# A change to a kernel

A Trainium2 kernel in raw Bass. Each change is traced through the code before it is run; then its result is given, and at the end why.

## The inputs

From the reference program:

~~~python
kernel_name = 'mk_xattn_ffn_d2_seqx_r8_51dac0'
~~~

The reference program's inputs, by name, type and shape:

~~~text
x: float32 [128, 64, 128]
ctx_1024: float32 [128, 64, 128]
L0_xattn_Wq: float32 [128, 128]
L0_xattn_bq: float32 [128]
L0_xattn_Wk: float32 [128, 128]
L0_xattn_bk: float32 [128]
L0_xattn_Wv: float32 [128, 128]
L0_xattn_bv: float32 [128]
L0_xattn_Wo: float32 [128, 128]
L0_xattn_bo: float32 [128]
L0_xattn_Wg: float32 [128, 1]
L0_xattn_ln_q_g: float32 [128]
L0_xattn_ln_q_b: float32 [128]
L0_xattn_ln_kv_g: float32 [128]
L0_xattn_ln_kv_b: float32 [128]
L0_xattn_ln_o_g: float32 [128]
L0_xattn_ln_o_b: float32 [128]
L0_ffn_w1_w: float32 [512, 128]
L0_ffn_w1_s: float32 [512]
L0_ffn_w2_w: float32 [512, 128]
L0_ffn_w2_s: float32 [512]
L0_ffn_h1_w: float32 [512, 512]
L0_ffn_h1_s: float32 [512]
L0_ffn_h2_w: float32 [512, 512]
L0_ffn_h2_s: float32 [512]
L0_ffn_w3_w: float32 [128, 512]
L0_ffn_w3_s: float32 [128]
L1_xattn_w_q: float32 [128, 128]
L1_xattn_b_q: float32 [128]
L1_xattn_w_k: float32 [128, 128]
L1_xattn_b_k: float32 [128]
L1_xattn_w_v: float32 [128, 128]
L1_xattn_b_v: float32 [128]
L1_xattn_w_o: float32 [128, 128]
L1_xattn_b_o: float32 [128]
L1_ffn_W1: float32 [128, 512]
L1_ffn_b1: float32 [512]
L1_ffn_W2: float32 [512, 128]
L1_ffn_b2: float32 [128]
~~~

## The kernel

This version passes the check below. Parts that the changes do not touch are left out, as marked.

~~~python
from contextlib import ExitStack
import concourse.bass as bass
from concourse import mybir
ALU = mybir.AluOpType
ACT = mybir.ActivationFunctionType
AX = mybir.AxisListType
F32 = mybir.dt.float32
F32R = mybir.dt.float32r
I32 = mybir.dt.int32
P = 128
EPS = 1e-5
HEADS = 16
# ... lines 13 to 16 left out
PAIR_COLS = 32
UNROLL = 4
def wait(eng, sem, count):
    if isinstance(count, int) and count <= 0:
        return
    eng.wait_ge(sem, count)
def span(i, width):
    return slice(i * width, (i + 1) * width) if isinstance(i, int) else bass.ds(i * width, width)
class Steps:
    def __init__(self, total, lead, lag, unroll):
        self.total, self.first, self.last, self.unroll = total, -lead, total + lag, unroll
        self.lo = -(-lag // unroll) * unroll
        self.hi = (total - lead) // unroll * unroll
    def run(self, eng, step):
        for j in range(self.first, self.lo):
            step(j, j % self.unroll)
        with eng.Fori(self.lo, self.hi, self.unroll) as base:
            for u in range(self.unroll):
                step(base + u, u)
        for j in range(self.hi, self.last):
            step(j, j % self.unroll)
    def on(self, i):
        return not isinstance(i, int) or 0 <= i < self.total
def column(a):
    return a.rearrange("(p a) -> p a", a=1)
def row_everywhere(a):
    return a.rearrange("(a n) -> a n", a=1).to_broadcast([P, P])
def prepare(nc, t, a):
    with ExitStack() as ctx:
        def sb(name, shape, dt=F32):
# ... lines 47 to 56 stand in the diff
        sums = sb("sums", [P, 4])
        vb = sb("vb", [P, 2])
        lo_top = sb("lo_top", [P, 1])
        vb_wide = sb("vb_wide", [P, 2, P])
# ... lines 61 to 67 stand in the diff
        v_zero = sem("v_zero")
        turned = sem("turned")
        hi_taken, lo_taken = sem("hi_taken"), sem("lo_taken")
        l1_taken = sem("l1_taken")
        lo_top_ready, lo_row_ready = sem("lo_top_ready"), sem("lo_row_ready")
# ... lines 73 to 100 stand in the diff
                         "L0_xattn_ln_kv_g", "L0_xattn_ln_kv_b", "L1_xattn_b_q", "L1_xattn_b_k", "L1_xattn_b_v"]
                for n, k in enumerate(names):
                    act.dma_start(cols[:, n:n + 1], column(a[k])).then_inc(ld_small, 16)
# ... lines 104 to 120 stand in the diff
                act.wait_ge(turned, 12)
                for n in (0, 1, 3):
                    act.activation(t.wa[:, 1, n, :], ps[:, 3, n * P:(n + 1) * P], ACT.Copy)
# ... lines 124 to 146 stand in the diff
                nc.gpsimd.affine_select(out=t.head_mask[:, :], in_=t.head_mask[:, :], compare_op=ALU.is_ge, fill=0.0,
                                        base=0, pattern=[[-HEAD_DIM, HEADS]], channel_multiplier=1).then_inc(consts_ready, 1)
# ... lines 149 to 171 stand in the diff
                    last = nc.tensor.transpose(ps[:, 3, r * P:(r + 1) * P], raw_l1[:, r, :], t.ident[:, :])
                last.then_inc(turned, 1)
                pe.wait_ge(lo_top_ready, 1)
                nc.tensor.transpose(ps_b[0:1, P:2 * P], lo_top[:, 0:1], t.ident[:, :]).then_inc(lo_row_ready, 1)
                pe.wait_ge(vb_ready, 1)
                nc.tensor.matmul(ps_r[:, 0, 0:P], vb_wide[:, 0, :], raw_l0[:, 3, :], start=True, stop=True)
                pe.wait_ge(l1_taken, 1)
                nc.tensor.matmul(ps_r[:, 1, 0:P], vb_wide[:, 1, :], t.wa[:, 1, 3, :], start=True, stop=True).then_inc(bias_row_ps, 1)
# ... lines 180 to 191 stand in the diff
                nc.vector.tensor_scalar(t.wa[:, 0, 2, :].rearrange(by_half[0], q=2, d=HEAD_DIM),
                                        raw_l0[:, 2, :].rearrange(by_half[1], q=2, d=HEAD_DIM), cols[:, 5:6], None, ALU.mult)
                nc.vector.tensor_copy(t.wa[:, 0, 3, :], raw_l0[:, 3, :])
                nc.vector.tensor_tensor(t.gate_w[:, :], cols[:, 10:11], cols[:, 3:4], ALU.mult)
                nc.vector.tensor_tensor_reduce(out=vb_wide[:, 0, :], in0=rows[:, 0, :], in1=rows[:, 1, :], scale=1.0, scalar=0.0,
                                               op0=ALU.mult, op1=ALU.add, accum_out=sums[:, 0:1]).then_inc(chain, 1)
                dve.wait_ge(chain, 1)
                nc.vector.tensor_scalar(t.gate_nb[:, :], sums[:, 0:1], -1.0, None, ALU.mult)
                dve.wait_ge(bias_ps, 1)
                nc.vector.tensor_tensor(sums[:, 1:2], ps_b[:, 0:1], cols[:, 0:1], ALU.add)
                nc.vector.tensor_tensor(t.qk_bias[:, 0, 1:2], ps_b[:, 1:2], cols[:, 1:2], ALU.add)
                nc.vector.tensor_tensor(vb[:, 0:1], ps_b[:, 2:3], cols[:, 2:3], ALU.add)
                nc.vector.tensor_copy(vb[:, 1:2], cols[:, 9:10])
                nc.vector.tensor_scalar(t.qk_bias[:, 1, 0:1], cols[:, 7:8], s, None, ALU.mult)
                nc.vector.tensor_copy(t.qk_bias[:, 1, 1:2], cols[:, 8:9]).then_inc(chain, 1)
                dve.wait_ge(chain, 2)
                nc.vector.tensor_scalar(t.qk_bias[:, 0, 0:1], sums[:, 1:2], s, None, ALU.mult)
                nc.vector.tensor_copy(vb_wide[:, :, :], vb[:, :].unsqueeze(2).to_broadcast([P, 2, P])).then_inc(vb_ready, 1)
                for g in range(11):
                    dve.wait_ge(hi_taken, g + 1)
# ... lines 212 to 218 stand in the diff
                nc.vector.tensor_reduce(out=lo_top[:, 0:1], in_=t.w_lo[:, :, :].rearrange("p g n -> p (g n)").bitcast(F32),
# ... lines 220 to 225 stand in the diff
                nc.vector.tensor_scalar(t.wa[:, 1, 0, :], t.wa[:, 1, 0, :], s, None, ALU.mult)
def attention(nc, t, layer):
    gated = layer == 0
    T = t.tiles
    steps = Steps(T, lead=5, lag=9, unroll=UNROLL)
    on = steps.on
    wq, wk, wv, wo = (t.wa[:, layer, n, :] for n in range(4))
    with ExitStack() as ctx:
        def sb(name, shape, dt=F32):
            return ctx.enter_context(nc.sbuf_tensor(f"{name}{layer}", shape, dt))
        def psum(name, n=1):
            return ctx.enter_context(nc.psum_tensor(f"{name}{layer}", [P, 512 * n], F32))
        def sem(name):
            return ctx.enter_context(nc.semaphore(f"{name}{layer}"))
        stats = sb("stats", [P, UNROLL, 2, 6])
        moments = sb("moments", [P, UNROLL, 2, 2])
        spread = sb("spread", [P, UNROLL, 3])
        rstd = sb("rstd", [P, UNROLL, 3])
        offset = sb("offset", [P, UNROLL, 2])
        normed = sb("normed", [P, UNROLL, 2, P])
        turned = sb("turned", [P, 2, 2, P])
        q_t = sb("q_t", [P, UNROLL, P])
        k_t = sb("k_t", [P, UNROLL, P])
        k_heads = sb("k_heads", [P, 2, HEADS, P])
        top = sb("top", [P, 2, HEADS])
        prob = sb("prob", [P, 2, HEADS * SEQ])
        prob_t = sb("prob_t", [P, 2, PAIRS, P])
        sums_t = sb("sums_t", [P, 2, 2, P])
        rden = sb("rden", [P, 2, PAIRS, 2])
        heads_out = sb("heads_out", [P, 2, P])
        out_t = sb("out_t", [P, 2, P])
        if gated:
# ... lines 258 to 302 left out
        closing_row = t.ln_o_b[:, :] if gated else t.bias_row[:, 1, :]
        NORMS = 2 if gated else 1
        def upto(count):
            return min(count, T) if isinstance(count, int) else count
        def rstd_step(j):
            return j + 6
        with nc.Block() as block:
            @block.tensor
            def _(pe):
                def step(j, u):
# ... lines 313 to 330 left out
                    if on(i):
# ... lines 332 to 334 left out
                        for half in range(2):
                            last = nc.tensor.transpose(ps_in[:, (2 + half) * P:(3 + half) * P], sums_t[:, s % 2, half, :], t.ident[:, :])
                        last.then_inc(sums_back, 1)
                    i, s = j + 3, (u + 3) % UNROLL
                    if on(i):
# ... lines 340 to 342 left out
                        for n in range(2):
                            last = nc.tensor.transpose(ps_in[:, n * P:(n + 1) * P], normed[:, s, n, :], t.ident[:, :])
                        last.then_inc(in_t_done, 1)
                    i, s = j - 4, u
                    if on(i):
# ... lines 348 to 350 left out
                        nc.tensor.transpose(ps_o[:, 2 * P:3 * P], heads_out[:, s % 2, :], t.ident[:, :]).then_inc(heads_t_done, 1)
                    i, s = j - 2, (u - 2) % UNROLL
                    if on(i):
                        wait(pe, prob_t_taken, i + 1)
                        wait(pe, sums_taken, i)
                        for b in range(PER_TILE):
                            for half in range(2):
                                for c in range(4):
                                    hp = 4 * half + c
                                    last = nc.tensor.matmul(
                                        ps_o[PAIR_COLS * c:PAIR_COLS * (c + 1), half * P + b * SEQ:half * P + (b + 1) * SEQ],
                                        t.v_by_pair[:, s, b * PAIRS + hp, :],
# ... lines 363 to 365 left out
                    if on(i):
                        wait(pe, exp_done, i + 1)
                        wait(pe, prob_t_taken, i)
                        for hp in range(PAIRS):
                            last = nc.tensor.transpose(ps_pt[:, hp * P:(hp + 1) * P],
                                                       prob[:, s % 2, hp * P:(hp + 1) * P], t.ident[:, :])
                        last.then_inc(prob_t_done, 1)
                    i, s = j + 2, (u + 2) % UNROLL
                    if on(i):
# ... lines 375 to 378 left out
                        for b in range(PER_TILE):
                            for h2 in range(2):
                                last = nc.tensor.matmul(
                                    ps_qkv[h2 * SEQ:(h2 + 1) * SEQ, 2 * P + b * SEQ:2 * P + (b + 1) * SEQ],
                                    turned[:, s % 2, 1, b * SEQ:(b + 1) * SEQ],
                                    wv[:, h2 * SEQ:(h2 + 1) * SEQ], start=True, stop=True)
                        if gated:
# ... lines 386 to 389 left out
            def _(act):
                def step(j, u):
                    i, s = j + 3, (u + 3) % UNROLL
                    if on(i):
                        wait(act, in_t_done, i + 1)
                        wait(act, qkv_done, i - 1)
                        nc.scalar.activation(turned[:, s % 2, :, :], ps_in[:, 0:2 * P].rearrange("p (n d) -> p n d", n=2),
                                             ACT.Copy).then_inc(in_t_taken, 1)
                    i, s = j - 4, u
                    if on(i):
# ... lines 400 to 402 left out
                        nc.scalar.activation(out_t[:, s % 2, :], ps_o[:, 2 * P:3 * P], ACT.Copy).then_inc(out_t_ready, 1)
                    i, s = j - 2, (u - 2) % UNROLL
                    if on(i):
                        wait(act, pv_done, i + 1)
                        wait(act, sums_back, i - 1)
                        nc.scalar.activation(sums_t[:, s % 2, :, :], ps_o[:, 0:2 * P].rearrange("p (n d) -> p n d", n=2),
                                             ACT.Copy).then_inc(sums_taken, 1)
                    i, s = j - 1, (u - 1) % UNROLL
                    if on(i):
                        wait(act, prob_t_done, i + 1)
                        wait(act, pv_done, i - 1)
                        nc.scalar.activation(prob_t[:, s % 2, :, :], ps_pt[:, :].rearrange("p (n d) -> p n d", n=PAIRS),
                                             ACT.Copy).then_inc(prob_t_taken, 1)
                    i, s = j + 2, (u + 2) % UNROLL
                    if on(i):
# ... lines 418 to 425 left out
                        for h2 in range(2):
                            rows = slice(h2 * SEQ, (h2 + 1) * SEQ)
                            last = nc.scalar.activation(
                                t.v_by_pair[rows, s, :, h2 * HEAD_DIM:(h2 + 1) * HEAD_DIM],
                                ps_qkv[rows, 2 * P:3 * P].rearrange("p (m d) -> p m d", d=HEAD_DIM), ACT.Copy)
                        if gated:
# ... lines 432 to 435 left out
                    if on(i):
                        wait(act, offset_ready, i + 1)
                        wait(act, in_t_done, i - 3)
                        src = (t.x[:, span(i, P)], t.ctx[:, span(i, P)])
# ... lines 440 to 442 left out
                        if not gated:
                            last = nc.scalar.activation(normed[:, s, 1, :], src[1], ACT.Copy)
# ... lines 445 to 450 left out
            def _(pool):
                def step(j, u):
# ... lines 453 to 461 left out
                    first, last = NORMS, 0
                    if on(i):
                        wait(pool, spread_ready, i + 1)
                        wait(pool, norm_ready, i - 3)
                        first, last = 0, NORMS
                    if gated and on(j - 7):
# ... lines 468 to 470 left out
                    if last:
                        nc.gpsimd.tensor_tensor(rstd[:, s, first:last], spread[:, s, first:last], t.minus_half[:, first:last],
# ... lines 473 to 478 left out
            def _(dve):
                def step(j, u):
# ... lines 481 to 486 left out
                    if gated and on(b):
                        wait(dve, y_done, b + 1)
                        wait(dve, x_done, b - 3)
                        nc.vector.tensor_tensor(y[:, sb_, :], ps_y[:, 0:P], t.bias_row[:, 0, :], ALU.add).then_inc(y_taken, 1)
                    if not gated and on(b):
                        wait(dve, y_done, b + 1)
                        wait(dve, biased, b + 1)
                        nc.vector.tensor_tensor(t.x[:, span(b, P)], ps_y[:, 0:P], t.x[:, span(b, P)], ALU.add).then_inc(y_taken, 1)
                    if on(c):
                        wait(dve, sums_back, c + 1)
                        wait(dve, in_t_taken, upto(j + 3))
                        nc.vector.reciprocal(rden[:, sc % 2, :, :], sums[:, :, 2 * HEAD_DIM:2 * HEAD_DIM + 2]).then_inc(rden_ready, 1)
                    if gated and on(b):
                        nc.vector.tensor_scalar(gate[:, sb_:sb_ + 1], gate_exp[:, span(b, 1)], 1.0, None, ALU.add).then_inc(y_chain, 1)
                        wait(dve, y_taken, b + 1)
                        nc.vector.bn_stats(y_stats[:, :], y[:, sb_, :]).then_inc(y_chain, 1)
                    if on(c):
                        wait(dve, rden_ready, c + 1)
                        wait(dve, heads_t_done, c - 1)
                        nc.vector.tensor_tensor(heads_out[:, sc % 2, :].rearrange("p (m h d) -> p m h d", h=2, d=HEAD_DIM),
                                                sums[:, :, 0:2 * HEAD_DIM].rearrange("p m (h d) -> p m h d", d=HEAD_DIM),
                                                rden[:, sc % 2, :, :].unsqueeze(3).to_broadcast([P, PAIRS, 2, HEAD_DIM]),
                                                ALU.mult).then_inc(heads_ready, 1)
                    if gated and on(b):
                        wait(dve, y_chain, 5 * b + 2)
                        nc.vector.reciprocal(gate[:, sb_:sb_ + 1], gate[:, sb_:sb_ + 1]).then_inc(y_chain, 1)
                        nc.vector.bn_aggr(y_moments[:, sb_, :], y_stats[:, :]).then_inc(y_chain, 1)
                    if gated and on(a):
                        wait(dve, rstd_ready, rstd_step(j - 1))
                        wait(dve, x_done, a)
                        nc.vector.tensor_tensor(y_scale[:, 0:1], rstd[:, sa, 2:3], gate[:, sa:sa + 1], ALU.mult)
                        nc.vector.scalar_tensor_tensor(out=y_gain[:, :], in0=y[:, sa, :], scalar=y_moments[:, sa, 0:1],
                                                       in1=t.ln_o_g[:, :], op0=ALU.subtract, op1=ALU.mult).then_inc(y2_chain, 1)
                    if gated and on(b):
# ... lines 521 to 526 stand in the diff
                            last = nc.vector.bn_stats(stats[:, sf, n, :], src[n])
                        last.then_inc(ln_chain, 1)
                    if gated and on(a):
                        wait(dve, y2_chain, a + 1)
                        wait(dve, biased, a + 1)
                        nc.vector.scalar_tensor_tensor(out=t.x[:, span(a, P)], in0=y_gain[:, :], scalar=y_scale[:, 0:1],
                                                       in1=t.x[:, span(a, P)], op0=ALU.mult, op1=ALU.add).then_inc(x_done, 1)
                    if gated and on(b):
                        wait(dve, y_chain, 5 * b + 5)
                        wait(dve, rstd_ready, rstd_step(j - 3))
                        nc.vector.tensor_scalar(spread[:, sb_, 2:3], y_tmp[:, sb_:sb_ + 1], EPS, None,
                                                ALU.add).then_inc(y_spread_ready, 1)
                    if on(k):
                        if on(f):
                            wait(dve, ln_chain, 2 * f + 1)
                            wait(dve, offset_ready, f - 3)
                        wait(dve, scores_done, k + 1)
                        nc.vector.tensor_reduce(out=top[:, u % 2, :], in_=ps_s[:, :].rearrange("p (h k) -> p h k", h=HEADS),
                                                op=ALU.max, axis=AX.X).then_inc(top_ready, 1)
                    if on(f):
                        if not on(k):
                            wait(dve, ln_chain, 2 * f + 1)
                            wait(dve, offset_ready, f - 3)
                        for n in range(NORMS):
                            last = nc.vector.bn_aggr(moments[:, sf, n, :], stats[:, sf, n, :])
                        last.then_inc(ln_chain, 1)
                    if on(j + 4):
                        wait(dve, rstd_ready, rstd_step(j - 1))
                        wait(dve, norm_ready, j + 1)
                        nc.vector.scalar_tensor_tensor(out=offset[:, u, 0:NORMS], in0=moments[:, u, 0:NORMS, 0], scalar=-1.0,
                                                       in1=rstd[:, u, 0:NORMS], op0=ALU.mult, op1=ALU.mult).then_inc(offset_ready, 1)
                    if on(f):
                        wait(dve, ln_chain, 2 * f + 2)
                        wait(dve, rstd_ready, rstd_step(j - 4))
                        if gated:
# ... lines 562 to 573 left out
def split_products(nc, out, w_hi, w_lo, x_hi, x_lo, first, last):
    if w_lo is not None:
        nc.tensor.matmul(out, w_lo, x_hi, start=first, stop=False)
    nc.tensor.matmul(out, w_hi, x_lo, start=first and w_lo is None, stop=False)
# ... lines 578 to 580 left out
def gated_feed_forward(nc, t):
    N = t.tiles // CHUNK_TILES
    steps = Steps(N, lead=2, lag=2, unroll=1)
    on = steps.on
    LEVELS = 3
    with ExitStack() as ctx:
        def sb(name, shape, dt=F32):
            return ctx.enter_context(nc.sbuf_tensor(f"g_{name}", shape, dt))
        def psum(name, n=1):
            return ctx.enter_context(nc.psum_tensor(f"g_{name}", [P, 512 * n], F32))
        def sem(name):
            return ctx.enter_context(nc.semaphore(f"g_{name}"))
# ... lines 593 to 603 left out
        ps = psum("ps", 6)
# ... lines 605 to 622 left out
        def bank(n):
            return ps[:, n * 512:(n + 1) * 512]
        def pair(o):
            return (4, 0, 2, 4)[o]
        with nc.Block() as block:
            @block.tensor
            def _(pe):
                def program(with_lo):
                    def w(g, cols):
                        return t.w_hi[:, g, cols], t.w_lo[:, g, cols] if with_lo else None
                    def turn_in(i):
                        if on(i):
                            wait(pe, norm_ready, i + 1)
                            wait(pe, x_lo_ready, i)
                            for k in range(CHUNK_TILES):
                                last = nc.tensor.transpose(ps_in[:, k * P:(k + 1) * P], normed[:, k, :], t.ident[:, :])
# ... lines 639 to 650 left out
                    def middle(i, level):
# ... lines 652 to 654 left out
                        for o in range(4):
                            if level == 1:
                                wait(pe, act_ready[2], 4 * (i - 1) + o + 1)
                            elif isinstance(i, int) and i + 1 >= N:
# ... lines 659 to 674 left out
                    def turn_back(i):
                        if on(i):
                            wait(pe, out_taken, i + 1)
                            for k in range(CHUNK_TILES):
                                last = nc.tensor.transpose(ps_out[:, k * P:(k + 1) * P], out_t[:, k * P:(k + 1) * P], t.ident[:, :])
# ... lines 680 to 695 left out
            def _(act):
                def hidden(i, level):
                    if not on(i):
                        return
                    for o in range(4):
                        wait(act, done[level], 4 * i + o + 1)
                        wait(act, lo_ready[level], 4 * i + o - 1)
                        if o < 2:
                            if level == 1:
                                wait(act, lo_ready[2], 4 * i)
                            elif isinstance(i, int) and i + 1 >= N:
# ... lines 707 to 712 left out
                def split_hi(i, level, o):
                    wait(act, act_ready[level], 4 * i + o + 1)
                    wait(act, *readers(i, level))
                    nc.scalar.activation(h_hi[level][:, o, :], h[:, o % 2, :], ACT.Copy).then_inc(hi_ready[level], 1)
                def readers(i, level):
                    if level == LEVELS - 1:
                        return out_done, i
                    return done[level + 1], 4 * i
                def take_in(i):
                    if on(i):
                        wait(act, in_t_done, i + 1)
                        wait(act, done[0], 4 * i)
                        nc.scalar.activation(x_hi[:, :], ps_in[:, :], ACT.Copy).then_inc(x_hi_ready, 1)
                def take_out(i):
                    if on(i):
                        wait(act, out_done, i + 1)
                        wait(act, back_done, i)
                        nc.scalar.activation(out_t[:, :], ps_out[:, :], ACT.Copy, scale=t.s3[:, 0:1]).then_inc(out_taken, 1)
                def silu_stage(i, after):
                    if not on(i):
                        take_out(after)
                        return
                    for o in range(4):
                        wait(act, done[0], 4 * i + o + 1)
                        wait(act, act_ready[0], 4 * i + o - 1)
                        nc.scalar.activation(silu[:, o % 2, :], bank(pair(o)), ACT.Silu,
                                             scale=t.s[:, 0, o:o + 1]).then_inc(silu_ready, 1)
                        if o > 0:
                            split_hi(i, 0, o - 1)
                        if o == 1:
                            take_out(after)
                    split_hi(i, 0, 3)
                def step(j, u):
                    take_in(j + 1)
# ... lines 747 to 752 stand in the diff
                def step(j, u):
                    if on(j + 2):
                        wait(pool, spread_ready, j + 3)
                        wait(pool, norm_ready, j + 2)
                        nc.gpsimd.tensor_tensor(rstd[:, :], spread[:, :], t.minus_half[:, 0:CHUNK_TILES], ALU.pow).then_inc(rstd_ready, 1)
                steps.run(pool, step)
            @block.vector
            def _(dve):
                def split_lo(i, level, o):
                    wait(dve, hi_ready[level], 4 * i + o + 1)
                    nc.vector.tensor_tensor(h_lo[level][:, o, :], h[:, o % 2, :], h_hi[level][:, o, :].bitcast(F32),
                                            ALU.subtract).then_inc(lo_ready[level], 1)
                def measure(i):
                    for k in range(CHUNK_TILES):
                        last = nc.vector.bn_stats(stats[:, k, :], t.x[:, span(i * CHUNK_TILES + k, P)])
                    last.then_inc(stats_chain, 1)
                    wait(dve, stats_chain, 2 * i + 1)
                def moments_of(i):
                    for k in range(CHUNK_TILES):
                        last = nc.vector.bn_aggr(moments[:, k, :], stats[:, k, :])
                    last.then_inc(stats_chain, 1)
                    wait(dve, stats_chain, 2 * i + 2)
                    wait(dve, rstd_ready, i)
                    nc.vector.tensor_scalar(spread[:, :], moments[:, :, 1], EPS, None, ALU.add).then_inc(spread_ready, 1)
                def normalise(i):
                    if not on(i):
                        return
                    wait(dve, rstd_ready, i + 1)
                    wait(dve, in_t_done, i)
                    for k in range(CHUNK_TILES):
# ... lines 783 to 789 left out
                        nc.vector.tensor_tensor(x_lo[:, :], ps_in[:, :], x_hi[:, :].bitcast(F32), ALU.subtract).then_inc(x_lo_ready, 1)
                def product_stage(i):
                    if not on(i):
                        return
                    for o in range(4):
                        wait(dve, silu_ready, 4 * i + o + 1)
                        wait(dve, *((lo_ready[0], 4 * i + o - 1) if o > 1 else (lo_ready[1], 4 * i)))
                        nc.vector.scalar_tensor_tensor(out=h[:, o % 2, :], in0=bank(pair(o) + 1), scalar=t.s[:, 1, o:o + 1],
                                                       in1=silu[:, o % 2, :], op0=ALU.mult, op1=ALU.mult).then_inc(act_ready[0], 1)
                        if o > 0:
                            split_lo(i, 0, o - 1)
                    split_lo(i, 0, 3)
                def residual(i):
                    if on(i):
                        wait(dve, back_done, i + 1)
                        nc.vector.tensor_tensor(t.x[:, span(i, CHUNK)], ps_out[:, :], t.x[:, span(i, CHUNK)], ALU.add).then_inc(x_done, 1)
                def step(j, u):
                    split_in(j + 1)
                    if on(j + 2):
                        measure(j + 2)
                    if on(j):
                        split_lo(j, 1, 0)
                    if on(j + 2):
                        moments_of(j + 2)
                    if on(j):
                        for o in range(1, 4):
                            split_lo(j, 1, o)
                    product_stage(j + 1)
                    residual(j - 1)
                    normalise(j + 2)
# ... lines 820 to 825 stand in the diff
    steps = Steps(N, lead=3, lag=3, unroll=2)
    on = steps.on
    with ExitStack() as ctx:
        def sb(name, shape, dt=F32):
            return ctx.enter_context(nc.sbuf_tensor(f"p_{name}", shape, dt))
        def psum(name, n=1):
            return ctx.enter_context(nc.psum_tensor(f"p_{name}", [P, 512 * n], F32))
        def sem(name):
            return ctx.enter_context(nc.semaphore(f"p_{name}"))
        stats = sb("stats", [P, 2, CHUNK_TILES, 6])
        moments = sb("moments", [P, 2, CHUNK_TILES, 2])
        spread = sb("spread", [P, 2, CHUNK_TILES])
        rstd = sb("rstd", [P, 2, CHUNK_TILES])
        normed = sb("normed", [P, 2, CHUNK_TILES, P])
        x_hi, x_lo = sb("x_hi", [P, 2, CHUNK], F32R), sb("x_lo", [P, 2, CHUNK], F32R)
        h = sb("h", [P, 4, CHUNK])
        h_hi, h_lo = sb("h_hi", [P, 2, 4, CHUNK], F32R), sb("h_lo", [P, 2, 4, CHUNK], F32R)
        out_t = sb("out_t", [P, 2, CHUNK])
        ps = psum("ps", 4)
        ps_in = psum("ps_in")
        ps_out = psum("ps_out", 2)
        ps_back = psum("ps_back")
        stats_chain = sem("stats_chain")
        spread_ready = sem("spread_ready")
        rstd_ready = sem("rstd_ready")
        norm_ready = sem("norm_ready")
        in_t_done = sem("in_t_done")
        x_hi_ready = sem("x_hi_ready")
        x_lo_ready = sem("x_lo_ready")
        up_done = sem("up_done")
# ... lines 856 to 865 left out
        with nc.Block() as block:
            @block.tensor
            def _(pe):
                def step(j, u):
                    if on(j):
                        wait(pe, x_lo_ready, j + 1)
                        for o in range(4):
                            cols = slice(o * P, (o + 1) * P)
                            wait(pe, h_ready, 4 * (j - 1) + o + 1)
                            last = split_products(nc, bank(ps, o), t.f1_hi[:, 0, cols], t.f1_lo[:, 0, cols],
# ... lines 876 to 878 left out
                    if on(i):
                        wait(pe, norm_ready, i + 1)
                        wait(pe, x_lo_ready, i)
                        for k in range(CHUNK_TILES):
                            last = nc.tensor.transpose(ps_in[:, k * P:(k + 1) * P], normed[:, s, k, :], t.ident[:, :])
                        last.then_inc(in_t_done, 1)
                    i, s = j - 1, 1 - u
                    if on(i):
                        wait(pe, lo_ready, 4 * i + 4)
                        wait(pe, out_taken, i - 1)
                        for c in range(4):
                            cols = slice(c * P, (c + 1) * P)
                            last = split_products(nc, bank(ps_out, s), t.f1_hi[:, 1, cols], t.f1_lo[:, 1, cols],
# ... lines 892 to 894 left out
                    if on(i):
                        wait(pe, out_taken, i + 1)
                        wait(pe, x_done, i)
                        for k in range(CHUNK_TILES):
                            last = nc.tensor.transpose(ps_back[:, k * P:(k + 1) * P], out_t[:, s, k * P:(k + 1) * P], t.ident[:, :])
# ... lines 900 to 902 left out
            def _(act):
                def step(j, u):
                    i, s = j - 2, u
                    if on(i):
                        wait(act, out_done, i + 1)
                        wait(act, back_done, i - 1)
                        nc.scalar.activation(out_t[:, s, :], bank(ps_out, s), ACT.Identity, bias=t.b2[:, 0:1]).then_inc(out_taken, 1)
                    if on(j):
                        wait(act, out_done, j - 1)
                    for o in range(5):
                        if on(j) and o < 4:
                            wait(act, up_done, 4 * j + o + 1)
                            wait(act, lo_ready, 4 * j + o - 3)
                            nc.scalar.activation(h[:, o, :], bank(ps, o), ACT.Relu, bias=t.b1[:, o:o + 1]).then_inc(h_ready, 1)
                        if on(j) and o > 0:
                            wait(act, h_ready, 4 * j + o)
                            nc.scalar.activation(h_hi[:, u, o - 1, :], h[:, o - 1, :], ACT.Copy).then_inc(hi_ready, 1)
                        i, s = j + 1, 1 - u
                        if on(i) and o == 2:
                            wait(act, in_t_done, i + 1)
                            wait(act, up_done, 4 * (i - 1))
                            nc.scalar.activation(x_hi[:, s, :], ps_in[:, :], ACT.Copy).then_inc(x_hi_ready, 1)
# ... lines 925 to 982 left out
            def _(sp):
                xs = t.x[:, :].rearrange("p (t d) -> p t d", d=P)
                with sp.Fori(0, N) as i:
                    wait(sp, x_done, i + 1)
                    sp.dma_start(t.out.rearrange("(t b) s d -> (b s) t d", b=PER_TILE)[:, bass.ds(i * CHUNK_TILES, CHUNK_TILES), :],
                                 xs[:, bass.ds(i * CHUNK_TILES, CHUNK_TILES), :]).then_inc(stored, 16)
                sp.wait_ge(stored, 16 * N)
class Tensors:
    pass
def two_layer_xattn_ffn(nc, a, out):
    with ExitStack() as ctx:
        def sb(name, shape, dt=F32):
            return ctx.enter_context(nc.sbuf_tensor(name, shape, dt))
        t = Tensors()
        t.out = out
        t.tiles = a["x"].shape[0] // PER_TILE
        t.x = sb("x_res", [P, t.tiles * P])
        t.ctx = sb("ctx_res", [P, t.tiles * P])
        t.ident = sb("ident", [P, P])
        t.head_mask = sb("head_mask", [P, HEADS])
        t.minus_half = sb("minus_half", [P, 4])
        t.v_by_pair = sb("v_by_pair", [P, UNROLL, PER_TILE * PAIRS, PAIR_COLS])
        t.wa = sb("wa", [P, 2, 4, P])
        t.qk_bias = sb("qk_bias", [P, 2, 2])
        t.bias_row = sb("bias_row", [P, 2, P])
        t.ln_o_g = sb("ln_o_g", [P, P])
        t.ln_o_b = sb("ln_o_b", [P, P])
        t.gate_w = sb("gate_w", [P, 1])
        t.gate_nb = sb("gate_nb", [P, 1])
        t.w_hi = sb("w_hi", [P, 11, 512], F32R)
        t.w_lo = sb("w_lo", [P, 11, 512], F32R)
# ... lines 1014 to 1019 stand in the diff
        t.b2 = sb("b2", [P, 1])
        prepare(nc, t, a)
        attention(nc, t, 0)
        gated_feed_forward(nc, t)
        attention(nc, t, 1)
        plain_feed_forward(nc, t)
def kernel(**inputs):
    import numpy as np
    import concourse.bacc as bacc
    from concourse.bass_utils import run_bass_kernel_spmd
    nc = bacc.Bacc("TRN2", target_bir_lowering=False, num_devices=1)
    arrays, args = {}, {}
    for name, value in inputs.items():
        array = np.ascontiguousarray(value)
        arrays[f"in_{name}"] = array
        args[name] = nc.dram_tensor(f"in_{name}", array.shape, mybir.dt.from_np(array.dtype), kind="ExternalInput").ap()
    x = inputs["x"]
    out = nc.dram_tensor("out_x", x.shape, F32, kind="ExternalOutput").ap()
    two_layer_xattn_ffn(nc, args, out)
    r = run_bass_kernel_spmd(nc, [arrays], core_ids=[0])
    return r.results[0]["out_x"]
~~~

## The check

Each version is built for the chip and then run in the instruction-level simulator with its race detector on. The run must end, and the outputs must be finite and agree with the reference within bounds. A version can fail by a data race, a semaphore race, a deadlock, NaN or inf, wrong values, a read of memory that it has not written, or a refusal by the build. The simulator fills memory that was never written with NaN and refuses most reads of bytes that still belong to an earlier tile.

## Change 1, to the kernel above

~~~diff
--- before.py
+++ after.py
@@ -47,10 +47,12 @@
             return ctx.enter_context(nc.sbuf_tensor(name, shape, dt))
         def sem(name):
             return ctx.enter_context(nc.semaphore(name))
-        raw = sb("raw_ffn0", [P, 11, 4, P])
+        raw_up = sb("raw_up", [P, 2, 4, P])
+        raw_mid = sb("raw_mid", [P, 2, 4, 512])
+        raw_down = sb("raw_down", [P, 512])
         raw_l1 = sb("raw_l1", [P, 4, P])
         raw_l0 = sb("raw_l0", [P, 4, P])
-        raw_w1 = sb("raw_w1", [P, 4, P])
+        raw_w1 = sb("raw_w1", [P, 512])
         raw_w2 = sb("raw_w2", [P, 4, P])
         cols = sb("cols", [P, 11])
         rows = sb("rows", [P, 2, P])
@@ -61,7 +63,8 @@
         ps = ctx.enter_context(nc.psum_tensor("prep_ps", [P, 4, 512], F32))
         ps_b = ctx.enter_context(nc.psum_tensor("prep_ps_b", [P, 512], F32))
         ps_r = ctx.enter_context(nc.psum_tensor("prep_ps_r", [P, 2, 512], F32))
-        ld_small, ld_l, ld_x, ld_c = sem("ld_small"), sem("ld_l"), sem("ld_x"), sem("ld_c")
+        ld_small, ld_rows = sem("ld_small"), sem("ld_rows")
+        ld_l, ld_l1 = sem("ld_l"), sem("ld_l1")
         ld_raw = [sem(f"ld_raw{g}") for g in range(5)]
         ld_w = sem("ld_w")
         ident_zero, ident_ready, consts_ready = sem("ident_zero"), sem("ident_ready"), sem("consts_ready")
@@ -73,28 +76,31 @@
         bias_ps, bias_row_ps = sem("bias_ps"), sem("bias_row_ps")
         vb_ready = sem("vb_ready")
         chain = sem("prep_chain")
-        scaled = sem("prep_scaled")
-        XQ = 4
-        NT = t.tiles // XQ
-        GROUPS = [("w1", 0), ("w2", 0)] + [("h1", c) for c in range(4)] + [("h2", c) for c in range(4)] + [("w3", 0)]
         with nc.Block() as block:
             @block.sync
             def _(sp):
-                sp.dma_start(raw_l0[:, 0, :], a["L0_xattn_Wq"]).then_inc(ld_l, 16)
-                sp.dma_start(raw_l0[:, 1, :], a["L0_xattn_Wk"]).then_inc(ld_l, 16)
-                sp.dma_start(raw_l0[:, 2, :], a["L0_xattn_Wv"]).then_inc(ld_l, 16)
-                sp.dma_start(raw_l0[:, 3, :], a["L0_xattn_Wo"]).then_inc(ld_l, 16)
-                for n, k in enumerate(("w_q", "w_k", "w_v", "w_o")):
-                    sp.dma_start(raw_l1[:, n, :], a[f"L1_xattn_{k}"]).then_inc(ld_l, 16)
                 xv = a["x"].rearrange("(t b) s d -> (b s) t d", b=PER_TILE)
                 cv = a["ctx_1024"].rearrange("(t b) s d -> (b s) t d", b=PER_TILE)
                 xs = t.x[:, :].rearrange("p (t d) -> p t d", d=P)
                 cs = t.ctx[:, :].rearrange("p (t d) -> p t d", d=P)
-                for n in range(XQ):
-                    sp.dma_start(xs[:, n * NT:(n + 1) * NT, :], xv[:, n * NT:(n + 1) * NT, :]).then_inc(ld_x, 16)
-                    sp.dma_start(cs[:, n * NT:(n + 1) * NT, :], cv[:, n * NT:(n + 1) * NT, :]).then_inc(ld_c, 16)
-                sp.wait_ge(ld_x, 16 * XQ)
-                sp.wait_ge(ld_c, 16 * XQ)
+                def load_tiles(n):
+                    first, last = (t.load_steps + [t.tiles])[n:n + 2]
+                    sp.dma_start(xs[:, first:last, :], xv[:, first:last, :]).then_inc(t.tiles_loaded[n], 16)
+                    sp.dma_start(cs[:, first:last, :], cv[:, first:last, :]).then_inc(t.tiles_loaded[n], 16)
+                for n, k in enumerate(("Wq", "Wk", "Wv", "Wo")):
+                    sp.dma_start(raw_l0[:, n, :], a[f"L0_xattn_{k}"]).then_inc(ld_l, 16)
+                for n, k in enumerate(("w1", "w2", "h1", "h2")):
+                    rows_in = a[f"L0_ffn_{k}_w"].rearrange("(r p) i -> p r i", p=P)
+                    dst = raw_up[:, n, :, :] if n < 2 else raw_mid[:, n - 2, :, :]
+                    sp.dma_start(dst, rows_in).then_inc(ld_raw[n], 16)
+                sp.dma_start(raw_down[:, :], a["L0_ffn_w3_w"]).then_inc(ld_raw[4], 16)
+                for n, k in enumerate(("w_q", "w_k", "w_v", "w_o")):
+                    sp.dma_start(raw_l1[:, n, :], a[f"L1_xattn_{k}"]).then_inc(ld_l1, 16)
+                load_tiles(0)
+                sp.dma_start(raw_w1[:, :], a["L1_ffn_W1"]).then_inc(ld_w, 16)
+                sp.dma_start(raw_w2[:, :, :], a["L1_ffn_W2"].rearrange("(c p) o -> p c o", p=P)).then_inc(ld_w, 16)
+                for n in range(1, len(t.load_steps)):
+                    load_tiles(n)
             @block.scalar
             def _(act):
                 names = ["L0_xattn_bq", "L0_xattn_bk", "L0_xattn_bv", "L0_xattn_ln_q_g", "L0_xattn_ln_q_b",
@@ -104,17 +110,6 @@
                 act.dma_start(cols[:, 10:11], a["L0_xattn_Wg"]).then_inc(ld_small, 16)
                 act.dma_start(rows[:, 0, :], row_everywhere(a["L0_xattn_Wg"].rearrange("d a -> (d a)"))).then_inc(ld_small, 16)
                 act.dma_start(rows[:, 1, :], row_everywhere(a["L0_xattn_ln_q_b"])).then_inc(ld_small, 16)
-                act.dma_start(t.bias_row[:, 0, :], row_everywhere(a["L0_xattn_bo"])).then_inc(ld_small, 16)
-                act.dma_start(t.bias_row[:, 1, :], row_everywhere(a["L1_xattn_b_o"])).then_inc(ld_small, 16)
-                act.dma_start(t.ln_o_g[:, :], row_everywhere(a["L0_xattn_ln_o_g"])).then_inc(ld_small, 16)
-                act.dma_start(t.ln_o_b[:, :], row_everywhere(a["L0_xattn_ln_o_b"])).then_inc(ld_small, 16)
-                for n, k in enumerate(("w1_s", "w2_s", "h1_s", "h2_s")):
-                    act.dma_start(t.s[:, n, :], a[f"L0_ffn_{k}"].rearrange("(o p) -> p o", p=P),
-                                  allow_slow_non_contiguous=True).then_inc(ld_small, 16)
-                act.dma_start(t.s3[:, :], column(a["L0_ffn_w3_s"])).then_inc(ld_small, 16)
-                act.dma_start(t.b1[:, :], a["L1_ffn_b1"].rearrange("(o p) -> p o", p=P),
-                              allow_slow_non_contiguous=True).then_inc(ld_small, 16)
-                act.dma_start(t.b2[:, :], column(a["L1_ffn_b2"])).then_inc(ld_small, 16)
                 for g in range(11):
                     act.wait_ge(turned, g + 1)
                     act.activation(t.w_hi[:, g, :], ps[:, g % 4, :], ACT.Copy).then_inc(hi_taken, 1)
@@ -124,23 +119,13 @@
                 act.activation(t.wa[:, 1, 2, :].rearrange("p (q c d) -> p q c d", q=2, d=HEAD_DIM),
                                ps[:, 3, 2 * P:3 * P].rearrange("p (c q d) -> p q c d", q=2, d=HEAD_DIM), ACT.Copy).then_inc(l1_taken, 1)
                 act.wait_ge(ld_w, 32)
-                act.activation(t.f1_hi[:, 0, :], raw_w1[:, :, :], ACT.Copy)
+                act.activation(t.f1_hi[:, 0, :], raw_w1[:, :], ACT.Copy)
                 act.activation(t.f1_hi[:, 1, :], raw_w2[:, :, :], ACT.Copy).then_inc(hi_taken, 1)
             @block.gpsimd
             def _(pool):
-                pool.dma_start(raw[:, 0, :, :], a["L0_ffn_w1_w"].rearrange("(r p) i -> p r i", p=P)).then_inc(ld_raw[0], 16)
-                pool.dma_start(raw[:, 1, :, :], a["L0_ffn_w2_w"].rearrange("(r p) i -> p r i", p=P)).then_inc(ld_raw[1], 16)
-                for g0, k, s in ((2, "h1_w", 2), (6, "h2_w", 3)):
-                    for c in range(4):
-                        pool.dma_start(raw[:, g0 + c, :, :], a[f"L0_ffn_{k}"][:, c * P:(c + 1) * P]
-                                       .rearrange("(r p) i -> p r i", p=P)).then_inc(ld_raw[s], 16)
-                pool.dma_start(raw[:, 10, :, :], a["L0_ffn_w3_w"].rearrange("p (c i) -> p c i", i=P)).then_inc(ld_raw[4], 16)
-                pool.dma_start(raw_w1[:, :, :], a["L1_ffn_W1"].rearrange("p (o i) -> p o i", i=P)).then_inc(ld_w, 16)
-                pool.dma_start(raw_w2[:, :, :], a["L1_ffn_W2"].rearrange("(c p) o -> p c o", p=P)).then_inc(ld_w, 16)
                 nc.gpsimd.memset(t.ident[:, :], 0.0).then_inc(ident_zero, 1)
                 nc.gpsimd.memset(t.head_mask[:, :], 1.0).then_inc(ident_zero, 1)
                 nc.gpsimd.memset(t.minus_half[:, :], -0.5)
-                nc.gpsimd.memset(t.v_by_pair[:, :, :, :], 0.0).then_inc(v_zero, 1)
                 pool.wait_ge(ident_zero, 2)
                 nc.gpsimd.affine_select(out=t.ident[:, :], in_=t.ident[:, :], compare_op=ALU.not_equal, fill=1.0,
                                         base=0, pattern=[[-1, P]], channel_multiplier=1).then_inc(ident_ready, 1)
@@ -149,23 +134,38 @@
                 pool.wait_ge(consts_ready, 1)
                 nc.gpsimd.affine_select(out=t.head_mask[:, :], in_=t.head_mask[:, :], compare_op=ALU.is_ge, fill=0.0,
                                         base=HEAD_DIM - 1, pattern=[[HEAD_DIM, HEADS]], channel_multiplier=-1).then_inc(consts_ready, 1)
+                pool.dma_start(t.bias_row[:, 0, :], row_everywhere(a["L0_xattn_bo"])).then_inc(ld_rows, 16)
+                pool.dma_start(t.bias_row[:, 1, :], row_everywhere(a["L1_xattn_b_o"])).then_inc(ld_rows, 16)
+                pool.dma_start(t.ln_o_g[:, :], row_everywhere(a["L0_xattn_ln_o_g"])).then_inc(ld_rows, 16)
+                pool.dma_start(t.ln_o_b[:, :], row_everywhere(a["L0_xattn_ln_o_b"])).then_inc(ld_rows, 16)
+                for n, k in enumerate(("w1_s", "w2_s", "h1_s", "h2_s")):
+                    pool.dma_start(t.s[:, n, :], a[f"L0_ffn_{k}"].rearrange("(o p) -> p o", p=P),
+                                   allow_slow_non_contiguous=True).then_inc(t.scales_loaded, 16)
+                pool.dma_start(t.s3[:, :], column(a["L0_ffn_w3_s"])).then_inc(t.scales_loaded, 16)
+                pool.dma_start(t.b1[:, :], a["L1_ffn_b1"].rearrange("(o p) -> p o", p=P),
+                               allow_slow_non_contiguous=True).then_inc(t.scales_loaded, 16)
+                pool.dma_start(t.b2[:, :], column(a["L1_ffn_b2"])).then_inc(t.scales_loaded, 16)
+                pool.wait_ge(ld_rows, 64)
             @block.tensor
             def _(pe):
-                pe.wait_ge(ld_l, 128)
-                pe.wait_ge(ld_small, 16 * 24)
+                pe.wait_ge(ld_l, 64)
+                pe.wait_ge(ld_small, 16 * 13)
                 nc.tensor.matmul(ps_b[:, 0:1], raw_l0[:, 0, :], cols[:, 4:5], start=True, stop=True)
                 nc.tensor.matmul(ps_b[:, 1:2], raw_l0[:, 1, :], cols[:, 6:7], start=True, stop=True)
                 nc.tensor.matmul(ps_b[:, 2:3], raw_l0[:, 2, :], cols[:, 6:7], start=True, stop=True).then_inc(bias_ps, 1)
                 pe.wait_ge(ident_ready, 1)
                 for g in range(11):
-                    which = g if g < 2 else 2 if g < 6 else 3 if g < 10 else 4
-                    pe.wait_ge(ld_raw[which], 64 if which in (2, 3) else 16)
+                    matrix = g if g < 2 else 2 + (g - 2) // 4
+                    blocks = [raw_up[:, g, r, :] if g < 2 else raw_down[:, r * P:(r + 1) * P] if g == 10
+                              else raw_mid[:, matrix - 2, r, (g - 2) % 4 * P:((g - 2) % 4 + 1) * P] for r in range(4)]
+                    pe.wait_ge(ld_raw[matrix], 16)
                     if g >= 4:
                         pe.wait_ge(hi_taken, g - 3)
                         pe.wait_ge(lo_taken, g - 3)
                     for r in range(4):
-                        last = nc.tensor.transpose(ps[:, g % 4, r * P:(r + 1) * P], raw[:, g, r, :], t.ident[:, :])
+                        last = nc.tensor.transpose(ps[:, g % 4, r * P:(r + 1) * P], blocks[r], t.ident[:, :])
                     last.then_inc(turned, 1)
+                pe.wait_ge(ld_l1, 64)
                 pe.wait_ge(hi_taken, 8)
                 pe.wait_ge(lo_taken, 8)
                 for r in range(4):
@@ -180,12 +180,13 @@
             @block.vector
             def _(dve):
                 s = float(HEAD_DIM) ** -0.5
+                nc.vector.memset(t.v_by_pair[:, :, :, :], 0.0).then_inc(v_zero, 1)
                 dve.wait_ge(v_zero, 1)
                 for h2 in range(2):
                     c0 = 2 * HEAD_DIM + h2
                     nc.vector.memset(t.v_by_pair[h2 * SEQ:(h2 + 1) * SEQ, :, :, c0:c0 + 1], 1.0)
-                dve.wait_ge(ld_l, 128)
-                dve.wait_ge(ld_small, 16 * 24)
+                dve.wait_ge(ld_l, 64)
+                dve.wait_ge(ld_small, 16 * 13)
                 nc.vector.tensor_scalar(t.wa[:, 0, 0, :], raw_l0[:, 0, :], cols[:, 3:4], s, ALU.mult, ALU.mult)
                 nc.vector.tensor_scalar(t.wa[:, 0, 1, :], raw_l0[:, 1, :], cols[:, 5:6], None, ALU.mult)
                 by_half = "p (q c d) -> p q c d", "p (c q d) -> p q c d"
@@ -212,7 +213,7 @@
                     nc.vector.tensor_tensor(t.w_lo[:, g, :], ps[:, g % 4, :], t.w_hi[:, g, :].bitcast(F32), ALU.subtract).then_inc(lo_taken, 1)
                 dve.wait_ge(lo_taken, 11)
                 dve.wait_ge(hi_taken, 12)
-                nc.vector.tensor_tensor(t.f1_lo[:, 0, :], raw_w1[:, :, :].rearrange("p o i -> p (o i)"),
+                nc.vector.tensor_tensor(t.f1_lo[:, 0, :], raw_w1[:, :],
                                         t.f1_hi[:, 0, :].bitcast(F32), ALU.subtract)
                 nc.vector.tensor_tensor(t.f1_lo[:, 1, :], raw_w2[:, :, :].rearrange("p o i -> p (o i)"),
                                         t.f1_hi[:, 1, :].bitcast(F32), ALU.subtract)
@@ -220,6 +221,7 @@
                                         op=ALU.max, axis=AX.X, apply_absolute_value=True).then_inc(lo_top_ready, 1)
                 dve.wait_ge(lo_row_ready, 1)
                 nc.vector.tensor_reduce(out=t.lo_bits[0:1, 0:1], in_=ps_b[0:1, P:2 * P], op=ALU.max, axis=AX.X)
+                dve.wait_ge(ld_rows, 64)
                 dve.wait_ge(bias_row_ps, 1)
                 nc.vector.tensor_tensor(t.bias_row[:, 0, :], t.bias_row[:, 0, :], ps_r[:, 0, 0:P], ALU.add)
                 nc.vector.tensor_tensor(t.bias_row[:, 1, :], t.bias_row[:, 1, :], ps_r[:, 1, 0:P], ALU.add)
@@ -521,6 +523,8 @@
                         wait(dve, y_chain, 5 * b + 4)
                         nc.vector.tensor_scalar(y_tmp[:, sb_:sb_ + 1], y_moments[:, sb_, 1:2], gate[:, sb_:sb_ + 1], gate[:, sb_:sb_ + 1],
                                                 ALU.mult, ALU.mult).then_inc(y_chain, 1)
+                    if gated and isinstance(f, int) and f in t.load_steps:
+                        wait(dve, t.tiles_loaded[t.load_steps.index(f)], 32)
                     if on(f):
                         src = (t.x[:, span(f, P)], t.ctx[:, span(f, P)])
                         for n in range(NORMS):
@@ -747,6 +751,7 @@
                     hidden(j, 1)
                     silu_stage(j + 1, after=j - 1)
                     hidden(j, 2)
+                wait(act, t.scales_loaded, 16 * 7)
                 steps.run(act, step)
             @block.gpsimd
             def _(pool):
@@ -820,6 +825,7 @@
                     if on(j):
                         for o in range(4):
                             split_lo(j, 2, o)
+                wait(dve, t.scales_loaded, 16 * 7)
                 steps.run(dve, step)
 def plain_feed_forward(nc, t):
     N = t.tiles // CHUNK_TILES
@@ -1014,6 +1020,9 @@
         t.lo_bits = sb("lo_bits", [P, 1])
         t.f1_hi = sb("f1_hi", [P, 2, 512], F32R)
         t.f1_lo = sb("f1_lo", [P, 2, 512], F32R)
+        t.scales_loaded = ctx.enter_context(nc.semaphore("scales_loaded"))
+        t.load_steps = [0, 8, 16]
+        t.tiles_loaded = [ctx.enter_context(nc.semaphore(f"tiles_loaded{n}")) for n in range(len(t.load_steps))]
         t.s = sb("s", [P, 4, 4])
         t.s3 = sb("s3", [P, 1])
         t.b1 = sb("b1", [P, 4])
~~~

### Trace

1. Hunks in order.
 - Buffers: `raw` [P,11,4,P] becomes `raw_up` [P,2,4,P], `raw_mid` [P,2,4,512] and `raw_down` [P,512]; `raw_w1` becomes [P,512].
 - Semaphores: `ld_x`, `ld_c`, `scaled` go; `ld_rows`, `ld_l1` come.
 - SP: issues all FFN0 weights, the L1 weights, W1/W2, and x/ctx in three groups. The closing waits on x and ctx go.
 - ACT: loses 11 small loads; reads `raw_w1[:, :]`.
 - Pool: loses the weight loads and the `v_by_pair` memset; gains four row loads on `ld_rows`, seven on `t.scales_loaded`, and a wait for 64.
 - PE: new counts for `ld_l` and `ld_small`, new `blocks`, a wait on `ld_l1`.
 - DVE: memset of `v_by_pair`, new counts, `ld_rows` wait.
 - Attention DVE: `tiles_loaded` wait. Gated FFN: ACT and DVE wait for `scales_loaded` 112.
 - Outer: four semaphores and `load_steps = [0, 8, 16]`.

2. Removed names. All of `prepare` is printed, in the kernel or in the diff. `raw` was read only by the PE transpose, now `blocks[r]`. `XQ`, `NT`, `GROUPS` and `scaled` have no remaining use there. `ld_x` and `ld_c` were waited on only by SP. No name dangles.

3. Counts on `ld_small`. The names list is bq, bk, bv, ln_q_g, ln_q_b, ln_kv_g, ln_kv_b, b_q, b_k, b_v: 10. Column 10 and two rows make 13, so 208 is the full total. The former 24 was 13 plus 4 rows, 4 scales, s3, b1 and b2, which is 24. The 11 moved loads split into 4 on `ld_rows` (64) and 7 on `scales_loaded` (112). Both waits ask for the full sum, and the Trainium skill's DMA page says only the full count means that all data has landed.

4. Counts on the weights. `ld_l` has four DMAs, 64. `ld_l1` has four, 64. `ld_raw[n]` has one DMA each, n = 0..3 in the loop and 4 for `raw_down`, and PE waits for 16. `ld_w` has two, and ACT waits for 32. No partial-count wait exists on a shared semaphore.

5. Transpose sources by hand. g=0: matrix 0, `raw_up[:, 0, r, :]`. g=2: matrix 2+0=2, `raw_mid[:, 0, r, 0:128]`. g=5: matrix 2, columns 384:512. g=6: matrix 3, `raw_mid[:, 1, r, 0:128]`. g=10: matrix 2+8//4=4, `raw_down[:, r*P:(r+1)*P]`; the conditional reaches `g == 10` before it could index `raw_mid` with 2. The old source for h1 was `[:, c*P:(c+1)*P]` laid out as p r i, which is the same element set. The old w3 block c held columns c*128 onward, the same again. The `hi_taken`/`lo_taken` guards on the four PSUM banks are unchanged.

6. `raw_l1` readers. Only the PE transposes read it, now after `pe.wait_ge(ld_l1, 64)`. Could the DVE read it under the smaller `ld_l` count? Its operands there are `raw_l0[:, 0..3, :]`, so no.

7. `v_by_pair`. The DVE memset increments `v_zero`, and the DVE waits for 1 before writing the ones columns 16 and 17. The same-engine overwrite is therefore ordered by a semaphore. ACT writes this buffer only in the later attention block. Pool's `minus_half` and identity chain keep their `ident_zero` wait of 2.

8. `bias_row`, `ln_o_g`, `ln_o_b`. DVE's in-place add on `bias_row` follows `dve.wait_ge(ld_rows, 64)`. Pool also ends with `pool.wait_ge(ld_rows, 64)`, and the DVE wait covers `ln_o_g` and `ln_o_b` too, before any attention engine starts. No deadlock: the Pool loads depend only on Pool's own chain.

9. DMA rules on Pool. Everything is fp32 to fp32 with a repeated source, which the skill's DMA page allows. The element-wise loads give 512 descriptors each, five of them; with the 128-row loads that is about 3300 pairs. At 16 bytes that is near 53 KB per side, spread over 16 partitions of carveout with 16 KiB each, so it fits.

10. The scale loads. They write `t.s`, `t.s3`, `t.b1`, `t.b2`, all outer buffers, and increment an outer semaphore, so freeing the prepare buffers harms nothing. The first printed readers are `take_out`, `silu_stage` and `product_stage`, on ACT and DVE, both behind the 112 wait placed before `steps.run`. `plain_feed_forward` comes later.

11. Do tiles reach their readers in time? `f` is defined in unseen lines, but it can be derived. `rstd_step(j - 1)` = j+5 is required for the offset of tile j+4, so Pool's count j+6 belongs to tile j+5, and `spread` of f waits for j+2, four slots back. Hence f = j+5, matching lead 5. `lo` = -(-9 // 4)*4 = 12, so the Python prologue runs j = -5..11 and f = 0..16. f=0 waits on group 0, f=8 (j=3) on group 1, f=16 (j=11) on group 2. All three are integers, emitted before the Fori. From j=12 on, f≥17 belongs to the last group, already waited for.

12. Could the prologue miss 16? The range ends at `lo` exclusive, so j=11 is in it: f=16 is its very last step. Each group raises its semaphore by 32 (x and ctx), and the wait is for 32.

13. Other readers of `t.x` and `t.ctx` in layer 0. ACT's normalisation waits `offset_ready, i + 1`, and the DVE raises that only after the tile's statistics, behind the load wait. The final DVE update waits on `biased`. Pool's bias add stands in left-out lines; it cannot be checked line by line, and nothing printed places it ahead of normalisation. DMA for tiles 8 onward touches other bytes than tiles 0..7. Layer 1 runs after the layer 0 block, whose DVE waited for all groups.

14. Space and semaphores. 4096+16384+2048 = 22528 bytes, equal to 11*4*128*4. `raw_w1` stays 2048. Four outer semaphores are added, against the 256 on the core, of which some are reserved.

15. Weighing. No failure was found. The riskiest access is the load of tiles 16 onward, still in flight while layer 0 runs; it is closed by `wait(dve, t.tiles_loaded[t.load_steps.index(f)], 32)` at j=11, together with `offset_ready` for ACT. The remaining doubt is in left-out lines and the tile count, which must exceed 16 for the third group to be nonempty. The version should pass.

Verdict before the run: it passes the check (chance of passing: 87 in 100).

### Result

The version passed the check.

## Why change 1 passed

A near version failed with a semaphore race:

~~~text
SemaphoreRace: DVE (I-2937) waits for semaphore $100 tiles_loaded >= 64, which can be met by SP (I-69) (incremented it to 48), SP (I-70) (incremented it to 64) and also by SP (I-71) (incremented it to 80), SP (I-72) (incremented it to 96): on hardware the wait may pass after either.
~~~

From that version to this one:

~~~diff
--- before.py
+++ after.py
@@ -84,7 +84,8 @@
                 xs = t.x[:, :].rearrange("p (t d) -> p t d", d=P)
                 cs = t.ctx[:, :].rearrange("p (t d) -> p t d", d=P)
-                def load_tiles(first, last):
-                    sp.dma_start(xs[:, first:last, :], xv[:, first:last, :]).then_inc(t.tiles_loaded, 16)
-                    sp.dma_start(cs[:, first:last, :], cv[:, first:last, :]).then_inc(t.tiles_loaded, 16)
+                def load_tiles(n):
+                    first, last = (t.load_steps + [t.tiles])[n:n + 2]
+                    sp.dma_start(xs[:, first:last, :], xv[:, first:last, :]).then_inc(t.tiles_loaded[n], 16)
+                    sp.dma_start(cs[:, first:last, :], cv[:, first:last, :]).then_inc(t.tiles_loaded[n], 16)
                 for n, k in enumerate(("Wq", "Wk", "Wv", "Wo")):
                     sp.dma_start(raw_l0[:, n, :], a[f"L0_xattn_{k}"]).then_inc(ld_l, 16)
@@ -96,9 +97,9 @@
                 for n, k in enumerate(("w_q", "w_k", "w_v", "w_o")):
                     sp.dma_start(raw_l1[:, n, :], a[f"L1_xattn_{k}"]).then_inc(ld_l1, 16)
-                load_tiles(0, t.load_steps[1])
+                load_tiles(0)
                 sp.dma_start(raw_w1[:, :], a["L1_ffn_W1"]).then_inc(ld_w, 16)
                 sp.dma_start(raw_w2[:, :, :], a["L1_ffn_W2"].rearrange("(c p) o -> p c o", p=P)).then_inc(ld_w, 16)
-                for first, last in zip(t.load_steps[1:], t.load_steps[2:] + [t.tiles]):
-                    load_tiles(first, last)
+                for n in range(1, len(t.load_steps)):
+                    load_tiles(n)
             @block.scalar
             def _(act):
@@ -524,5 +525,5 @@
                                                 ALU.mult, ALU.mult).then_inc(y_chain, 1)
                     if gated and isinstance(f, int) and f in t.load_steps:
-                        wait(dve, t.tiles_loaded, 32 * (t.load_steps.index(f) + 1))
+                        wait(dve, t.tiles_loaded[t.load_steps.index(f)], 32)
                     if on(f):
                         src = (t.x[:, span(f, P)], t.ctx[:, span(f, P)])
@@ -1020,7 +1021,7 @@
         t.f1_hi = sb("f1_hi", [P, 2, 512], F32R)
         t.f1_lo = sb("f1_lo", [P, 2, 512], F32R)
-        t.tiles_loaded = ctx.enter_context(nc.semaphore("tiles_loaded"))
         t.scales_loaded = ctx.enter_context(nc.semaphore("scales_loaded"))
         t.load_steps = [0, 8, 16]
+        t.tiles_loaded = [ctx.enter_context(nc.semaphore(f"tiles_loaded{n}")) for n in range(len(t.load_steps))]
         t.s = sb("s", [P, 4, 4])
         t.s3 = sb("s3", [P, 1])
~~~

The removed `sp.wait_ge(ld_x, 16 * XQ)` and `sp.wait_ge(ld_c, 16 * XQ)` used to hold the prepare block until every tile had landed. Now the second and third groups may still be in flight when layer 0 starts, so reading `t.x` and `t.ctx` too early is the fault to rule out. `wait(dve, t.tiles_loaded[t.load_steps.index(f)], 32)` closes it. Each group has its own semaphore, raised by exactly two DMAs of 16, so 32 is the full total and means x and ctx of that group have landed.

The near version put all three groups on one `tiles_loaded`, six DMAs up to 96, and waited for `32 * (t.load_steps.index(f) + 1)`. Its message names the wait for 64: I-69 and I-70 count to 48 and 64, I-71 and I-72 to 80 and 96, and the wait may pass after either pair. SP issues all of them without a wait between, so increments of the last group can fill the count of the middle one. The message reports the ambiguous wait, and the DMA skill page states the rule: one semaphore per in-flight slot, since a later DMA's early engine completions can fill the count.

On a chip. No chip run of this version is shown, and a pass in the simulator leaves that open.

The trace in hindsight. The forecast was right. Steps 11 and 12 decided it: "wait is for 32", the full sum of one group's semaphore. Step 9's count holds: the four scale loads and `b1` make five of 512, and `s3`, `b2` and the four rows make six of 128, so 5*512 + 6*128 is 3328; its carveout fit was an estimate. Its "Everything is fp32 to fp32 with a repeated source" is false in the second half, since only the four row loads repeat their source. Step 3's "Both waits ask for the full sum" holds for `ld_small`, 13 DMAs and 208. Step 11 derived `f` from printed waits, and step 13 could not check Pool's bias add in left-out lines; the pass settles both for the simulator, and that the tile count suits `load_steps`.

To carry over. When a load is split into groups awaited separately, and a later group's increments are ordered neither after the wait nor after the increments that it counts, check that each group has its own semaphore and that the wait asks for that semaphore's full sum.
